# A change to a kernel

A Trainium2 kernel in Tile for eight cores. Each change is traced through the code before it is run; then its result is given, and at the end why.

## The inputs

From the reference program:

~~~python
kernel_name = 'mk_xattn_ffn_d1_seqx_r4_0c28ee'
~~~

The reference program's inputs, by name, type and shape, before any split over the cores:

~~~text
x: bfloat16 [8, 256, 256]
ctx_1024: bfloat16 [8, 256, 256]
L0_xattn_Wq: bfloat16 [256, 256]
L0_xattn_bq: bfloat16 [256]
L0_xattn_Wk: bfloat16 [256, 256]
L0_xattn_bk: bfloat16 [256]
L0_xattn_Wv: bfloat16 [256, 256]
L0_xattn_bv: bfloat16 [256]
L0_xattn_Wo: bfloat16 [256, 256]
L0_xattn_bo: bfloat16 [256]
L0_ffn_Wr: bfloat16 [8, 256]
L0_ffn_W1: bfloat16 [8, 1024, 256]
L0_ffn_b1: bfloat16 [8, 1024]
L0_ffn_W2: bfloat16 [8, 256, 1024]
L0_ffn_b2: bfloat16 [8, 256]
~~~

## The kernel

This version passes the check below.

~~~python
from concourse import mybir
from concourse.masks import make_identity
BF = mybir.dt.bfloat16
F32 = mybir.dt.float32
I32 = mybir.dt.int32
U32 = mybir.dt.uint32
A = mybir.AluOpType
AF = mybir.ActivationFunctionType
AX = mybir.AxisListType
E = mybir.EngineType
SAFE2 = 16.0 * 60.0 * 60.0
ALL = ("core_a", "core_b", "hbm")
def input_shard_spec():
    return {"x": (ALL, None, None), "ctx_1024": (ALL, None, None)}
def kernel(tc, ins, outs):
    nc = tc.nc
    out = outs[0]
    x = ins["x"][0]
    ctx = ins["ctx_1024"][0]
    Wq, Wk, Wv, Wo = (ins[f"L0_xattn_W{c}"][:, :] for c in "qkvo")
    bq, bv, bo = (ins[f"L0_xattn_b{c}"] for c in "qvo")
    Wr = ins["L0_ffn_Wr"][:, :]
    W1, b1 = ins["L0_ffn_W1"], ins["L0_ffn_b1"]
    W2, b2 = ins["L0_ffn_W2"], ins["L0_ffn_b2"]
    V, S, G, T = nc.vector, nc.scalar, nc.gpsimd, nc.tensor
    with (
        tc.sbuf_pool(name="const", bufs=1) as cp,
        tc.sbuf_pool(name="work", bufs=2) as wp,
        tc.psum_pool(name="ps", bufs=1) as pp,
        tc.manual_schedule(engines={E.PE, E.Activation, E.DVE, E.Pool}),
    ):
        BUFS = {"t": 3, "m": 1, "o": 1, "h": 2, "y": 1}
        def ps(tag, shape, dt, name):
            return pp.tile(shape, dt, name=name, tag=tag, bufs=BUFS[tag])
        ctxT = cp.tile([128, 2, 256], BF, name="ctxT")
        WvT = cp.tile([128, 2, 256], BF, name="WvT")
        WoT = cp.tile([128, 2, 256], BF, name="WoT")
        W1T = [cp.tile([128, 2, 1024], BF, name=f"W1T{e}") for e in range(8)]
        W2T = [cp.tile([128, 8, 256], BF, name=f"W2T{e}") for e in range(8)]
        xin = [cp.tile([128, 256], BF, name=f"xin{t}") for t in range(2)]
        Wqn = cp.tile([128, 2, 256], BF, name="Wqn")
        Wkn = cp.tile([128, 2, 256], BF, name="Wkn")
        Wrn = cp.tile([8, 256], BF, name="Wrn")
        b1n = cp.tile([64, 128], BF, name="b1n")
        b2n = cp.tile([8, 256], BF, name="b2n")
        bvo = cp.tile([1, 2, 256], BF, name="bvo")
        bpad = cp.tile([1, 16, 32], BF, name="bpad")
        ident = cp.tile([128, 128], BF, name="ident")
        r2 = "(t p) c -> p t c"
        S.dma_start(xin[0][:], x[0:128, :])
        S.dma_start(Wkn[:], Wk.rearrange(r2, p=128))
        S.dma_start(Wqn[:], Wq.rearrange(r2, p=128))
        nc.sync.dma_start_transpose(ctxT[:], ctx)
        nc.sync.dma_start_transpose(WvT[:], Wv)
        nc.sync.dma_start_transpose(WoT[:], Wo)
        for e in range(8):
            nc.sync.dma_start_transpose(W1T[e][:], W1[e])
            nc.sync.dma_start_transpose(W2T[e][:], W2[e])
        wz = cp.tile([128, 256], BF, name="wz")
        V.memset(wz[:], 0.0)
        make_identity(nc, ident[:])
        V.memset(bpad[:, :, 16:32], 0.0)
        G.dma_start(bpad[:, :, 0:16], bq[:].rearrange("(o h d) -> o h d", o=1, d=16))
        iota_i = cp.tile([128, 8], I32, name="iota_i")
        G.iota(iota_i[:], pattern=[[1, 8]], base=0, channel_multiplier=0)
        G.dma_start(xin[1][:], x[128:256, :])
        G.dma_start(bvo[:, 0, :], bv[:].unsqueeze(0))
        G.dma_start(bvo[:, 1, :], bo[:].unsqueeze(0))
        G.dma_start(Wrn[:], Wr)
        G.dma_start(b1n[:], b1[:, :].rearrange("e (t m) -> (e t) m", m=128))
        mhalf = cp.tile([128, 1], F32, name="mhalf")
        V.memset(mhalf[:], -0.5)
        ones = cp.tile([1, 256], BF, name="ones")
        V.memset(ones[:], 1.0)
        WkP = cp.tile([128, 2, 16, 32], BF, name="WkP")
        V.memset(WkP[:, :, :, 16:32], 0.0)
        WqP = cp.tile([128, 2, 16, 32], BF, name="WqP")
        V.memset(WqP[:, :, :, 16:32], 0.0)
        Vaug = cp.tile([128, 2, 16, 17], BF, name="Vaug")
        V.memset(Vaug[:, :, :, 16:17], 1.0)
        colones = cp.tile([128, 1], BF, name="colones")
        V.memset(colones[:], 1.0)
        blk = cp.tile([128, 4], BF, name="blk")
        V.memset(blk[:], 0.0)
        for j in range(4):
            V.memset(blk[32 * j : 32 * j + 32, j : j + 1], 1.0)
        identF = cp.tile([128, 128], F32, name="identF")
        V.tensor_copy(identF[:], ident[:])
        iota8 = cp.tile([128, 8], F32, name="iota8")
        V.tensor_copy(iota8[:], iota_i[:])
        dz = wp.tile([128, 1], F32, name="dz")
        S.copy(dz[:], mhalf[:])
        wu = ps("h", [128, 256], F32, "wu")
        def warm_pe(n):
            for _ in range(n):
                T.matmul(wu[:], wz[:, 0:128], wz[:], start=True, stop=True)
        warm_pe(14)
        def pad_tr(nat, nm):
            p = ps("t", [128, 2, 2, 128], BF, "p" + nm)
            for c in range(2):
                for o in range(2):
                    T.transpose(p[:, c, o, :], nat[:, o, c * 128 : c * 128 + 128], ident[:])
            return p
        def pad_copy(p, dst, c, eng):
            v = p[:, c].rearrange("p o (h d) -> p (o h) d", d=16)
            (eng.copy if eng is S else eng.tensor_copy)(dst[:, c, :, 0:16], v)
        def wslice(w, c, g):
            return w[:, c, 4 * g : 4 * g + 4, :].rearrange("p a b -> p (a b)")
        def q_mm(o, t, g, last=True):
            T.matmul(o, bpad[:, 4 * g : 4 * g + 4, :].rearrange("o a b -> o (a b)"), ones[:, 0:128], start=True, stop=False)
            for c in range(2):
                T.matmul(o, wslice(WqP, c, g), xnT[t][:, c, :], start=False, stop=(last and c == 1))
        def ln_stats(src, nm):
            st = wp.tile([128, 6], F32, name="st" + nm)
            mv = wp.tile([128, 2], F32, name="mv" + nm)
            ve = wp.tile([128, 1], F32, name="ve" + nm)
            rs = wp.tile([128, 1], F32, name="rs" + nm)
            V.bn_stats(st[:], src[:])
            V.bn_aggr(mv[:], st[:])
            V.tensor_scalar(ve[:], mv[:, 1:2], 1e-5, None, op0=A.add)
            G.tensor_tensor(rs[:], ve[:], mhalf[:], op=A.pow)
            return mv, rs
        def ln_apply(dst, src, mv, rs):
            V.tensor_scalar(dst[:], src[:], mv[:, 0:1], rs[:, 0:1], op0=A.subtract, op1=A.mult)
        KT = cp.tile([128, 4, 256], BF, name="KT")
        xnT = [cp.tile([128, 2, 128], BF, name=f"xnT{t}") for t in range(2)]
        QT = [cp.tile([128, 4, 128], BF, name=f"QT{t}") for t in range(2)]
        xn = [cp.tile([128, 256], BF, name=f"xn{t}") for t in range(2)]
        KS = cp.tile([128, 4, 256], BF, name="KS")
        QS = [cp.tile([128, 4, 128], BF, name=f"QS{t}") for t in range(2)]
        def k_mm(gp):
            kp = ps("ht"[gp], [128, 2, 256], F32, "kp")
            for i in range(2):
                for c in range(2):
                    T.matmul(kp[:, i, :], wslice(WkP, c, 2 * gp + i), ctxT[:, c, :], start=(c == 0), stop=(c == 1))
            return kp
        def x_tr(t):
            xp = ps("t", [128, 2, 128], BF, "xp")
            for c in range(2):
                T.transpose(xp[:, c, :], xn[t][:, c * 128 : c * 128 + 128], ident[:])
            return xp
        a0 = ln_stats(xin[0], "a0")
        pk = pad_tr(Wkn, "wk")
        pad_copy(pk, WkP, 0, V)
        pad_copy(pk, WkP, 1, S)
        ln_apply(xn[0], xin[0], *a0)
        a1 = ln_stats(xin[1], "a1")
        k0 = k_mm(0)
        S.copy(KT[:, 0:2, :], k0[:])
        pq = pad_tr(Wqn, "wq")
        xp0 = x_tr(0)
        pad_copy(pq, WqP, 0, V)
        V.tensor_copy(xnT[0][:], xp0[:])
        pad_copy(pq, WqP, 1, V)
        k1 = k_mm(1)
        S.copy(KT[:, 2:4, :], k1[:])
        G.tensor_tensor(KS[:], KT[:], KT[:], op=A.mult)
        def q_all(t):
            for gp, tag in enumerate("ym"):
                qp = ps(tag, [128, 2, 128], F32, f"qp{gp}")
                for i in range(2):
                    q_mm(qp[:, i, :], t, 2 * gp + i)
                V.tensor_copy(QT[t][:, 2 * gp : 2 * gp + 2, :], qp[:])
        q_all(0)
        PT = [cp.tile([128, 16, 2, 128], BF, name=f"PT{t}") for t in range(2)]
        Ops = [None, None]
        def st_mm(dst, n, q):
            g0, j = 2 * (n // 4), n % 4
            r = slice(32 * j, 32 * j + 32)
            for i in range(2):
                for k in range(2):
                    T.matmul(dst[:, i, k, :], KT[r, g0 + i, k * 128 : k * 128 + 128], q[r, i, :], start=True, stop=True)
        def st(t, n):
            g0 = 2 * (n // 4)
            tp = ps("t", [128, 2, 2, 128], F32, "tp")
            st_mm(tp, n, QT[t][:, g0 : g0 + 2, :])
            return tp
        def ex(t, n, tp):
            h0 = 8 * (n // 4) + n % 4
            return S.activation(PT[t][:, h0 : h0 + 5 : 4, :, :], tp[:], AF.Exp, scale=0.25)
        def pv(t, n):
            h0 = 8 * (n // 4) + n % 4
            for h in (h0, h0 + 4):
                for k in range(2):
                    T.matmul(Ops[t][:, h, 0:17], PT[t][:, h, k, :], Vaug[:, k, h, :], start=(k == 0), stop=(k == 1))
        def true_max_attention(t):
            negI = wp.tile([128, 128], BF, name="negI")
            V.tensor_scalar(negI[:], ident[:], -1.0, None, op0=A.mult)
            onerow = wp.tile([128, 128], BF, name="onerow")
            V.memset(onerow[:], 1.0)
            stg = wp.tile([128, 4, 128], BF, name="stg")
            V.memset(stg[:], 0.0)
            for gp in range(2):
                g0 = 2 * gp
                for j in range(4):
                    sp = ps("m", [128, 2, 256], F32, "sp")
                    r = slice(32 * j, 32 * j + 32)
                    for i in range(2):
                        T.matmul(sp[:, i, :], QT[t][r, g0 + i, :], KT[r, g0 + i, :], start=True, stop=True)
                    V.tensor_reduce(stg[:, g0 : g0 + 2, 32 * j], sp[:], axis=AX.X, op=A.max)
                mT = ps("y", [128, 2, 128], F32, "mT")
                for i in range(2):
                    T.matmul(mT[:, i, :], stg[:, g0 + i, :], negI[:], start=True, stop=True)
                ms = wp.tile([128, 2, 128], BF, name="ms")
                V.tensor_copy(ms[:], mT[:])
                for j in range(4):
                    tp = ps("y", [128, 2, 2, 128], F32, "tpm")
                    r = slice(32 * j, 32 * j + 32)
                    for i in range(2):
                        for k in range(2):
                            T.matmul(tp[:, i, k, :], KT[r, g0 + i, k * 128 : k * 128 + 128], QT[t][r, g0 + i, :], start=True, stop=False)
                            T.matmul(tp[:, i, k, :], onerow[r, :], ms[r, i, :], start=False, stop=True)
                    ex(t, 4 * gp + j, tp)
                    pv(t, 4 * gp + j)
        tps = {}
        def se(t, n):
            tps[t, n] = st(t, n)
            ex(t, n, tps[t, n])
        se(0, 0)
        for k in range(2):
            vp = ps("hy"[k], [128, 256], F32, "vp")
            for c in range(2):
                T.matmul(vp[:], ctxT[:, c, k * 128 : k * 128 + 128], WvT[:, c, :], start=(c == 0), stop=(c == 1))
            V.tensor_copy(Vaug[:, k, :, 0:16], vp[:].rearrange("p (h d) -> p h d", d=16))
        se(0, 1)
        ln_apply(xn[1], xin[1], *a1)
        se(0, 2)
        Ops[0] = ps("o", [128, 16, 32], F32, "Ops0")
        V.tensor_tensor(QS[0][:], QT[0][:], QT[0][:], op=A.mult)
        xp1 = ps("m", [128, 2, 128], BF, "xp1")
        for c in range(2):
            T.transpose(xp1[:, c, :], xn[1][:, c * 128 : c * 128 + 128], ident[:])
        V.tensor_copy(xnT[1][:], xp1[:])
        se(0, 3)
        pv(0, 0)
        q_all(1)
        V.tensor_tensor(QS[1][:], QT[1][:], QT[1][:], op=A.mult)
        se(0, 4)
        pv(0, 1)
        warm_pe(2)
        nrm = ps("m", [128, 4, 4, 4], F32, "nrm")
        for g in range(4):
            for k in range(2):
                T.matmul(nrm[:, k, g, :], KS[:, g, k * 128 : k * 128 + 128], blk[:], start=True, stop=True)
        for t in range(2):
            for g in range(4):
                T.matmul(nrm[:, 2 + t, g, :], QS[t][:, g, :], blk[:], start=True, stop=True)
        nm = wp.tile([128, 2], BF, name="nm")
        V.tensor_reduce(nm[:], nrm[:].rearrange("p (a b) g j -> p a (b g j)", a=2), axis=AX.X, op=A.max)
        se(0, 5)
        pv(0, 2)
        warm_pe(2)
        nt = ps("m", [1, 2, 128], F32, "nt")
        for i in range(2):
            T.matmul(nt[:, i, :], nm[:, i : i + 1], ident[:], start=True, stop=True)
        n2 = wp.tile([1, 2], F32, name="n2")
        V.tensor_reduce(n2[:], nt[:], axis=AX.X, op=A.max)
        bnd = wp.tile([1, 1], F32, name="bnd")
        V.tensor_tensor(bnd[:], n2[:, 0:1], n2[:, 1:2], op=A.mult)
        flag = wp.tile([1, 1], I32, name="flag")
        V.tensor_scalar(flag[:], bnd[:], SAFE2, None, op0=A.is_gt)
        se(0, 6)
        pv(0, 3)
        warm_pe(2)
        boX = cp.tile([1, 256], BF, name="boX")
        WrT = cp.tile([128, 2, 8], F32, name="WrT")
        b1T = cp.tile([128, 64], F32, name="b1T")
        cps = ps("h", [128, 2], F32, "cps")
        for c in range(2):
            T.matmul(cps[:, c : c + 1], bvo[:, 0, c * 128 : c * 128 + 128], ones[:, 0:1], start=True, stop=True)
        colb = wp.tile([128, 2], BF, name="colb")
        V.tensor_copy(colb[:], cps[:])
        wrp = ps("h", [128, 2, 8], BF, "wrp")
        for c in range(2):
            T.transpose(wrp[:, c, :], Wrn[:, c * 128 : c * 128 + 128], ident[0:8, 0:8])
        V.tensor_copy(WrT[:], wrp[:])
        se(0, 7)
        pv(0, 4)
        b1p = ps("m", [128, 64], BF, "b1p")
        T.transpose(b1p[:], b1n[:], ident[0:64, 0:64])
        V.tensor_copy(b1T[:], b1p[:])
        G.dma_start(b2n[:], b2[:, :])
        warm_pe(2)
        tps[1, 0] = st(1, 0)
        pv(0, 5)
        bop = ps("h", [1, 256], F32, "bop")
        T.matmul(bop[:], colb[:, 0:1], WoT[:, 0, :], start=True, stop=False)
        T.matmul(bop[:], colb[:, 1:2], WoT[:, 1, :], start=False, stop=False)
        T.matmul(bop[:], ones[:, 0:1], bvo[:, 1, :], start=False, stop=True)
        V.tensor_copy(boX[:], bop[:])
        tps[1, 1] = st(1, 1)
        pv(0, 6)
        pv(0, 7)
        unsafe = nc.values_load(flag[0:1, 0:1], min_val=0, max_val=1, engines=[E.PE, E.DVE, E.Activation])
        with tc.If(unsafe != 0):
            true_max_attention(0)
        x1 = [cp.tile([128, 256], F32, name=f"x1{t}") for t in range(2)]
        x2 = [cp.tile([128, 256], F32, name=f"x2{t}") for t in range(2)]
        x2T = [cp.tile([128, 2, 128], BF, name=f"x2T{t}") for t in range(2)]
        x2F = [cp.tile([128, 2, 128], F32, name=f"x2F{t}") for t in range(2)]
        wgt = [cp.tile([128, 8], F32, name=f"wgt{t}") for t in range(2)]
        acc = [cp.tile([128, 256], F32, name=f"acc{t}") for t in range(2)]
        OT = [cp.tile([128, 2, 128], BF, name=f"OT{t}") for t in range(2)]
        On = [cp.tile([128, 256], BF, name=f"On{t}") for t in range(2)]
        def tail_norm(t):
            rec = wp.tile([128, 16], F32, name="rec")
            V.reciprocal(rec[:], Ops[t][:, :, 16])
            V.tensor_tensor(
                On[t][:].rearrange("p (h d) -> p h d", d=16),
                Ops[t][:, :, 0:16],
                rec[:].unsqueeze(2).to_broadcast([128, 16, 16]),
                op=A.mult,
            )
        def tail_tr(t):
            op_ = ps("m", [128, 2, 128], BF, "op_")
            for c in range(2):
                T.transpose(op_[:, c, :], On[t][:, c * 128 : c * 128 + 128], ident[:])
            V.tensor_copy(OT[t][:], op_[:])
        def tail_wo(t):
            xo = ps("m", [128, 256], F32, "xo")
            T.matmul(xo[:], ones[:, 0:128], boX[:], start=True, stop=False)
            for c in range(2):
                T.matmul(xo[:], OT[t][:, c, :], WoT[:, c, :], start=False, stop=(c == 1))
            V.tensor_tensor(x1[t][:], xo[:], xin[t][:], op=A.add)
            return ln_stats(x1[t], f"b{t}")
        def tail_x2(t):
            xp = ps("m", [128, 2, 128], F32, "xp2")
            for c in range(2):
                T.transpose(xp[:, c, :], x2[t][:, c * 128 : c * 128 + 128], identF[:])
            V.tensor_copy(x2T[t][:], xp[:])
            V.tensor_copy(x2F[t][:], xp[:])
        def route_a(t):
            lg = ps("m", [128, 8], F32, "lg")
            for c in range(2):
                T.matmul(lg[:], x2F[t][:, c, :], WrT[:, c, :], start=(c == 0), stop=(c == 1))
            sc = wp.tile([128, 8], F32, name="sc")
            m8 = wp.tile([128, 8], F32, name="m8")
            i8 = wp.tile([128, 8], U32, name="i8")
            V.tensor_copy(sc[:], lg[:])
            V.max(m8[:], sc[:])
            V.max_index(i8[:], m8[:], sc[:])
            d = wp.tile([128, 1], F32, name="d")
            V.tensor_tensor(d[:], m8[:, 1:2], m8[:, 0:1], op=A.subtract)
            fi = wp.tile([128, 2], F32, name="fi")
            V.tensor_copy(fi[:], i8[:, 0:2])
            return d, fi
        def route_b(t, d, fi):
            th = wp.tile([128, 1], F32, name="th")
            S.activation(th[:], d[:], AF.Tanh, scale=0.5)
            w12 = wp.tile([128, 2], F32, name="w12")
            V.tensor_scalar(w12[:, 0:1], th[:], -0.5, 0.5, op0=A.mult, op1=A.add)
            V.tensor_scalar(w12[:, 1:2], th[:], 0.5, 0.5, op0=A.mult, op1=A.add)
            oh = wp.tile([128, 2, 8], F32, name="oh")
            for k in range(2):
                V.tensor_scalar(oh[:, k, :], iota8[:], fi[:, k : k + 1], w12[:, k : k + 1], op0=A.is_equal, op1=A.mult)
            V.tensor_tensor(wgt[t][:], oh[:, 0, :], oh[:, 1, :], op=A.add)
            wgb = wp.tile([128, 8], BF, name=f"wgb{t}")
            V.tensor_copy(wgb[:], wgt[t][:])
            return wgb
        def route_c(t, wgb):
            wTp = ps("m", [8, 128], BF, "wTp")
            T.transpose(wTp[:], wgb[:], ident[:])
            wT = wp.tile([8, 128], BF, name="wT")
            V.tensor_copy(wT[:], wTp[:])
            return wT
        def route_d(t, wT):
            b2p = ps("m", [128, 256], F32, "b2p")
            T.matmul(b2p[:], wT[:], b2n[:], start=True, stop=True)
            V.tensor_tensor(acc[t][:], b2p[:], x1[t][:], op=A.add)
        def s1(n):
            tps[1, n] = st(1, n)
        def e1(n):
            ex(1, n, tps[1, n])
        e1(0)
        e1(1)
        tail_norm(0)
        s1(2)
        e1(2)
        s1(3)
        e1(3)
        warm_pe(4)
        tail_tr(0)
        Ops[1] = ps("o", [128, 16, 32], F32, "Ops1")
        pv(1, 0)
        s1(4)
        e1(4)
        warm_pe(2)
        bq0 = tail_wo(0)
        pv(1, 1)
        s1(5)
        e1(5)
        pv(1, 2)
        warm_pe(2)
        s1(6)
        e1(6)
        pv(1, 3)
        warm_pe(3)
        s1(7)
        e1(7)
        ln_apply(x2[0], x1[0], *bq0)
        for n in range(4, 8):
            pv(1, n)
            warm_pe(2)
        with tc.If(unsafe != 0):
            true_max_attention(1)
        fin = [cp.tile([128, 256], BF, name=f"fin{t}") for t in range(2)]
        warm = wp.tile([128, 1], F32, name="warm")
        S.activation(warm[:], mhalf[:], AF.Gelu)
        def w1_half(t, e, hT, half):
            ph = ps("ht"[half], [128, 4, 128], F32, "ph")
            for i in range(4):
                m = 4 * half + i
                for c in range(2):
                    T.matmul(ph[:, i, :], W1T[e][:, c, m * 128 : m * 128 + 128], x2T[t][:, c, :], start=(c == 0), stop=(c == 1))
            if half == 0:
                for i in range(4):
                    S.activation(hT[:, i, :], ph[:, i, :], AF.Gelu, bias=b1T[:, e * 8 + i : e * 8 + i + 1])
            else:
                hb = wp.tile([128, 4, 128], F32, name="hb")
                V.tensor_tensor(hb[:], ph[:], b1T[:, e * 8 + 4 : e * 8 + 8].unsqueeze(2).to_broadcast([128, 4, 128]), op=A.add)
                S.activation(hT[:, 4:8, :], hb[:], AF.Gelu)
        def w2_mm(t, e, hT):
            py = ps("y", [128, 256], F32, "py")
            for m in range(8):
                T.matmul(py[:], hT[:, m, :], W2T[e][:, m, :], start=(m == 0), stop=(m == 7))
            return py
        def w2_acc(t, e, py, last):
            dst = fin if last else acc
            V.scalar_tensor_tensor(dst[t][:], py[:], wgt[t][:, e : e + 1], acc[t][:], op0=A.mult, op1=A.add)
        box = {}
        warm_pe(2)
        tail_x2(0)
        warm_pe(3)
        def f0():
            box["r0"] = route_a(0)
        def f1():
            box["wgb0"] = route_b(0, *box["r0"])
        def f2():
            tail_tr(1)
        def f3():
            box["wT0"] = route_c(0, box["wgb0"])
        def f4():
            box["b1"] = tail_wo(1)
        def f5():
            route_d(0, box["wT0"])
        def f6():
            ln_apply(x2[1], x1[1], *box["b1"])
        def f7():
            tail_x2(1)
        def f8():
            box["r1"] = route_a(1)
        def f9():
            box["wgb1"] = route_b(1, *box["r1"])
        def f10():
            box["wT1"] = route_c(1, box["wgb1"])
        def f11():
            route_d(1, box["wT1"])
        side = {
            (0, 0): [f0, lambda: tail_norm(1)],
            (0, 1): [f1, f2],
            (0, 2): [],
            (1, 0): [f3, f4],
            (1, 1): [f5],
            (1, 2): [],
            (2, 0): [f6],
            (2, 1): [f7],
            (3, 0): [f8],
            (3, 1): [f9],
            (4, 0): [f10],
            (4, 1): [f11],
        }
        order = [(0, 0), (0, 1), (0, 2), (0, 3), (1, 0), (1, 1), (1, 2), (1, 3), (0, 4), (0, 5), (1, 4), (0, 6), (0, 7), (1, 5), (1, 6), (1, 7)]
        hTs = []
        def run_w2(u):
            t, e = order[u]
            w2_acc(t, e, w2_mm(t, e, hTs[u]), e == 7)
        for u, (t, e) in enumerate(order):
            hTs.append(wp.tile([128, 8, 128], BF, name="hT", bufs=4))
            for half in range(2):
                w1_half(t, e, hTs[u], half)
                for f in side.get((u, half), ()):
                    f()
            if 1 <= u < 14:
                run_w2(u - 1)
        run_w2(13)
        run_w2(14)
        run_w2(15)
        every = [cp.tile([128, 8, 256], BF, name=f"every{t}") for t in range(2)]
        ov = out[:, :, :].rearrange("r (t p) h -> t p r h", p=128)
        for t in range(2):
            G.tensor_copy(every[t][:, 0, 0:8], fin[0][:, 0:8])
        with tc.collective(replica_groups=[list(range(8))], shared_outs=[every[0][:], every[1][:]], sems=2) as cc:
            for t in range(2):
                cc.remote_dma_broadcast_einops(every[t][:], fin[t][:], remote_sem=cc.sems[t], repeat="R p f -> S p R f")
                cc.wait_inc(cc.sems[t], 16, acquire=[every[t][:]])
                nc.sync.dma_start(ov[t], every[t][:])
~~~

## The check

Each version is built for the chip and then run in the instruction-level simulator with its race detector on. The run must end, and the outputs must be finite and agree with the reference within bounds. A version can fail by a data race, a semaphore race, a deadlock, NaN or inf, wrong values, a read of memory that it has not written, or a refusal by the build. The simulator fills memory that was never written with NaN and refuses most reads of bytes that still belong to an earlier tile. Tile gives a tile its slot at its first write; tiles of one tag take their slots in the order in which the code first writes them, while other ready work may be reordered; a deadlock over slots is found when the kernel is built.

## Change 1, to the kernel above

~~~diff
--- before.py
+++ after.py
@@ -45,6 +45,7 @@
         b2n = cp.tile([8, 256], BF, name="b2n")
         bvo = cp.tile([1, 2, 256], BF, name="bvo")
         bpad = cp.tile([1, 16, 32], BF, name="bpad")
+        bcol = cp.tile([128, 4], F32, name="bcol")
         ident = cp.tile([128, 128], BF, name="ident")
         r2 = "(t p) c -> p t c"
         S.dma_start(xin[0][:], x[0:128, :])
@@ -95,21 +96,22 @@
             for _ in range(n):
                 T.matmul(wu[:], wz[:, 0:128], wz[:], start=True, stop=True)
         warm_pe(14)
-        def pad_tr(nat, nm):
-            p = ps("t", [128, 2, 2, 128], BF, "p" + nm)
-            for c in range(2):
-                for o in range(2):
-                    T.transpose(p[:, c, o, :], nat[:, o, c * 128 : c * 128 + 128], ident[:])
+        bps = ps("m", [128, 4], F32, "bps")
+        for g in range(4):
+            T.matmul(bps[:, g : g + 1], bpad[:, 4 * g : 4 * g + 4, :].rearrange("o a b -> o (a b)"), ones[:, 0:1], start=True, stop=True)
+        def pad_tr(nat, c, tag):
+            p = ps(tag, [128, 2, 128], BF, "pw")
+            for o in range(2):
+                T.transpose(p[:, o, :], nat[:, o, c * 128 : c * 128 + 128], ident[:])
             return p
         def pad_copy(p, dst, c, eng):
-            v = p[:, c].rearrange("p o (h d) -> p (o h) d", d=16)
+            v = p[:].rearrange("p o (h d) -> p (o h) d", d=16)
             (eng.copy if eng is S else eng.tensor_copy)(dst[:, c, :, 0:16], v)
         def wslice(w, c, g):
             return w[:, c, 4 * g : 4 * g + 4, :].rearrange("p a b -> p (a b)")
-        def q_mm(o, t, g, last=True):
-            T.matmul(o, bpad[:, 4 * g : 4 * g + 4, :].rearrange("o a b -> o (a b)"), ones[:, 0:128], start=True, stop=False)
-            for c in range(2):
-                T.matmul(o, wslice(WqP, c, g), xnT[t][:, c, :], start=False, stop=(last and c == 1))
+        def q_mm(o, t, g):
+            for c in range(2):
+                T.matmul(o, wslice(WqP, c, g), xnT[t][:, c, :], start=(c == 0), stop=(c == 1))
         def ln_stats(src, nm):
             st = wp.tile([128, 6], F32, name="st" + nm)
             mv = wp.tile([128, 2], F32, name="mv" + nm)
@@ -140,18 +142,19 @@
                 T.transpose(xp[:, c, :], xn[t][:, c * 128 : c * 128 + 128], ident[:])
             return xp
         a0 = ln_stats(xin[0], "a0")
-        pk = pad_tr(Wkn, "wk")
-        pad_copy(pk, WkP, 0, V)
-        pad_copy(pk, WkP, 1, S)
+        pk = [pad_tr(Wkn, c, "t") for c in range(2)]
+        pad_copy(pk[0], WkP, 0, V)
+        pad_copy(pk[1], WkP, 1, S)
+        V.tensor_copy(bcol[:], bps[:])
         ln_apply(xn[0], xin[0], *a0)
         a1 = ln_stats(xin[1], "a1")
         k0 = k_mm(0)
         S.copy(KT[:, 0:2, :], k0[:])
-        pq = pad_tr(Wqn, "wq")
+        pq = [pad_tr(Wqn, c, "ty"[c]) for c in range(2)]
         xp0 = x_tr(0)
-        pad_copy(pq, WqP, 0, V)
+        pad_copy(pq[0], WqP, 0, V)
         V.tensor_copy(xnT[0][:], xp0[:])
-        pad_copy(pq, WqP, 1, V)
+        pad_copy(pq[1], WqP, 1, V)
         k1 = k_mm(1)
         S.copy(KT[:, 2:4, :], k1[:])
         G.tensor_tensor(KS[:], KT[:], KT[:], op=A.mult)
@@ -160,7 +163,9 @@
                 qp = ps(tag, [128, 2, 128], F32, f"qp{gp}")
                 for i in range(2):
                     q_mm(qp[:, i, :], t, 2 * gp + i)
-                V.tensor_copy(QT[t][:, 2 * gp : 2 * gp + 2, :], qp[:])
+                V.tensor_tensor(
+                    QT[t][:, 2 * gp : 2 * gp + 2, :], qp[:], bcol[:, 2 * gp : 2 * gp + 2].unsqueeze(2).to_broadcast([128, 2, 128]), op=A.add
+                )
         q_all(0)
         PT = [cp.tile([128, 16, 2, 128], BF, name=f"PT{t}") for t in range(2)]
         Ops = [None, None]
@@ -216,28 +221,36 @@
         def se(t, n):
             tps[t, n] = st(t, n)
             ex(t, n, tps[t, n])
-        se(0, 0)
+        def sts(t, *ns):
+            for n in ns:
+                tps[t, n] = st(t, n)
+        def exs(t, *ns):
+            for n in ns:
+                ex(t, n, tps[t, n])
+        sts(0, 0, 1)
+        exs(0, 0, 1)
         for k in range(2):
             vp = ps("hy"[k], [128, 256], F32, "vp")
             for c in range(2):
                 T.matmul(vp[:], ctxT[:, c, k * 128 : k * 128 + 128], WvT[:, c, :], start=(c == 0), stop=(c == 1))
             V.tensor_copy(Vaug[:, k, :, 0:16], vp[:].rearrange("p (h d) -> p h d", d=16))
-        se(0, 1)
         ln_apply(xn[1], xin[1], *a1)
-        se(0, 2)
+        sts(0, 2, 3)
+        exs(0, 2, 3)
         Ops[0] = ps("o", [128, 16, 32], F32, "Ops0")
-        V.tensor_tensor(QS[0][:], QT[0][:], QT[0][:], op=A.mult)
         xp1 = ps("m", [128, 2, 128], BF, "xp1")
         for c in range(2):
             T.transpose(xp1[:, c, :], xn[1][:, c * 128 : c * 128 + 128], ident[:])
         V.tensor_copy(xnT[1][:], xp1[:])
-        se(0, 3)
         pv(0, 0)
+        warm_pe(2)
         q_all(1)
+        V.tensor_tensor(QS[0][:], QT[0][:], QT[0][:], op=A.mult)
         V.tensor_tensor(QS[1][:], QT[1][:], QT[1][:], op=A.mult)
-        se(0, 4)
+        sts(0, 4, 5)
+        exs(0, 4, 5)
         pv(0, 1)
-        warm_pe(2)
+        pv(0, 2)
         nrm = ps("m", [128, 4, 4, 4], F32, "nrm")
         for g in range(4):
             for k in range(2):
@@ -247,9 +260,8 @@
                 T.matmul(nrm[:, 2 + t, g, :], QS[t][:, g, :], blk[:], start=True, stop=True)
         nm = wp.tile([128, 2], BF, name="nm")
         V.tensor_reduce(nm[:], nrm[:].rearrange("p (a b) g j -> p a (b g j)", a=2), axis=AX.X, op=A.max)
-        se(0, 5)
-        pv(0, 2)
-        warm_pe(2)
+        sts(0, 6, 7)
+        exs(0, 6, 7)
         nt = ps("m", [1, 2, 128], F32, "nt")
         for i in range(2):
             T.matmul(nt[:, i, :], nm[:, i : i + 1], ident[:], start=True, stop=True)
@@ -259,10 +271,11 @@
         V.tensor_tensor(bnd[:], n2[:, 0:1], n2[:, 1:2], op=A.mult)
         flag = wp.tile([1, 1], I32, name="flag")
         V.tensor_scalar(flag[:], bnd[:], SAFE2, None, op0=A.is_gt)
-        se(0, 6)
         pv(0, 3)
+        pv(0, 4)
         warm_pe(2)
         boX = cp.tile([1, 256], BF, name="boX")
+        xb = [cp.tile([128, 256], F32, name=f"xb{t}") for t in range(2)]
         WrT = cp.tile([128, 2, 8], F32, name="WrT")
         b1T = cp.tile([128, 64], F32, name="b1T")
         cps = ps("h", [128, 2], F32, "cps")
@@ -270,26 +283,26 @@
             T.matmul(cps[:, c : c + 1], bvo[:, 0, c * 128 : c * 128 + 128], ones[:, 0:1], start=True, stop=True)
         colb = wp.tile([128, 2], BF, name="colb")
         V.tensor_copy(colb[:], cps[:])
-        wrp = ps("h", [128, 2, 8], BF, "wrp")
+        wrp = ps("y", [128, 2, 8], BF, "wrp")
         for c in range(2):
             T.transpose(wrp[:, c, :], Wrn[:, c * 128 : c * 128 + 128], ident[0:8, 0:8])
         V.tensor_copy(WrT[:], wrp[:])
-        se(0, 7)
-        pv(0, 4)
-        b1p = ps("m", [128, 64], BF, "b1p")
-        T.transpose(b1p[:], b1n[:], ident[0:64, 0:64])
-        V.tensor_copy(b1T[:], b1p[:])
-        G.dma_start(b2n[:], b2[:, :])
-        warm_pe(2)
-        tps[1, 0] = st(1, 0)
-        pv(0, 5)
+        sts(1, 0)
         bop = ps("h", [1, 256], F32, "bop")
         T.matmul(bop[:], colb[:, 0:1], WoT[:, 0, :], start=True, stop=False)
         T.matmul(bop[:], colb[:, 1:2], WoT[:, 1, :], start=False, stop=False)
         T.matmul(bop[:], ones[:, 0:1], bvo[:, 1, :], start=False, stop=True)
         V.tensor_copy(boX[:], bop[:])
-        tps[1, 1] = st(1, 1)
+        pv(0, 5)
+        b1p = ps("m", [128, 64], BF, "b1p")
+        T.transpose(b1p[:], b1n[:], ident[0:64, 0:64])
+        V.tensor_copy(b1T[:], b1p[:])
+        G.dma_start(b2n[:], b2[:, :])
+        sts(1, 1)
         pv(0, 6)
+        bob = ps("y", [128, 256], F32, "bob")
+        T.matmul(bob[:], ones[:, 0:128], boX[:], start=True, stop=True)
+        V.tensor_tensor(xb[0][:], bob[:], xin[0][:], op=A.add)
         pv(0, 7)
         unsafe = nc.values_load(flag[0:1, 0:1], min_val=0, max_val=1, engines=[E.PE, E.DVE, E.Activation])
         with tc.If(unsafe != 0):
@@ -318,10 +331,9 @@
             V.tensor_copy(OT[t][:], op_[:])
         def tail_wo(t):
             xo = ps("m", [128, 256], F32, "xo")
-            T.matmul(xo[:], ones[:, 0:128], boX[:], start=True, stop=False)
-            for c in range(2):
-                T.matmul(xo[:], OT[t][:, c, :], WoT[:, c, :], start=False, stop=(c == 1))
-            V.tensor_tensor(x1[t][:], xo[:], xin[t][:], op=A.add)
+            for c in range(2):
+                T.matmul(xo[:], OT[t][:, c, :], WoT[:, c, :], start=(c == 0), stop=(c == 1))
+            V.tensor_tensor(x1[t][:], xo[:], xb[t][:], op=A.add)
             return ln_stats(x1[t], f"b{t}")
         def tail_x2(t):
             xp = ps("m", [128, 2, 128], F32, "xp2")
@@ -371,36 +383,33 @@
             tps[1, n] = st(1, n)
         def e1(n):
             ex(1, n, tps[1, n])
-        e1(0)
-        e1(1)
+        exs(1, 0, 1)
         tail_norm(0)
-        s1(2)
-        e1(2)
-        s1(3)
-        e1(3)
-        warm_pe(4)
+        V.tensor_tensor(xb[1][:], bob[:], xin[1][:], op=A.add)
+        sts(1, 2, 3)
+        exs(1, 2, 3)
+        warm_pe(2)
         tail_tr(0)
+        sts(1, 4)
+        exs(1, 4)
+        bq0 = tail_wo(0)
         Ops[1] = ps("o", [128, 16, 32], F32, "Ops1")
         pv(1, 0)
-        s1(4)
-        e1(4)
-        warm_pe(2)
-        bq0 = tail_wo(0)
         pv(1, 1)
-        s1(5)
-        e1(5)
+        sts(1, 5, 6)
+        exs(1, 5, 6)
         pv(1, 2)
-        warm_pe(2)
-        s1(6)
-        e1(6)
         pv(1, 3)
-        warm_pe(3)
-        s1(7)
-        e1(7)
+        warm_pe(2)
+        sts(1, 7)
+        exs(1, 7)
+        pv(1, 4)
+        warm_pe(2)
+        pv(1, 5)
+        warm_pe(2)
+        pv(1, 6)
         ln_apply(x2[0], x1[0], *bq0)
-        for n in range(4, 8):
-            pv(1, n)
-            warm_pe(2)
+        pv(1, 7)
         with tc.If(unsafe != 0):
             true_max_attention(1)
         fin = [cp.tile([128, 256], BF, name=f"fin{t}") for t in range(2)]
~~~

### Trace

Step 1. The hunks in order.
- `bcol` [128,4] F32 is added to the const pool.
- `bps` (tag "m", one slot) gets four one-column matmuls. `pad_tr` makes one [128,2,128] tile per `c` with a tag argument. `q_mm` loses its bias matmul.
- `pk` becomes two "t" tiles, and `bcol` is copied from `bps`. `pq` takes tags "t" and "y".
- `q_all` evacuates with an add of broadcast `bcol`.
- `sts` and `exs` pair the scores. `QS[0]` moves after `q_all(1)`.
- `xb` is new, and `wrp` moves from "h" to "y". `bop` and `b1p` change places. `bob` is a new "y" tile, read into `xb[0]`.
- `tail_wo` drops the bias matmul and adds `xb[t]`.
- After the first `If`, `xb[1]` is computed from `bob`. The second tile's schedule is regrouped.

Step 2. `bps`: who writes its operands, and is its slot free? `bpad` columns 0:16 come from a `G.dma_start` and columns 16:32 from a memset. `ones` is memset before. Both are traced before the matmuls. `bps` is the first tile of tag "m". Its only reader is `V.tensor_copy(bcol[:], bps[:])`, which precedes `q_all(0)`, whose `qp1` is the next "m" tile. Each matmul contracts one partition and writes column g with all 128 rows, with start and stop set. No sum spans two of them, so clearing the bank's bits between them costs nothing. Closed by the `bcol` copy.

Step 3. The bias through `bcol`: is it the same number? Column g, row 32j+d holds bq of head 4g+j at d, or 0 for d of 16 and over. `qp[:, i, :]` is group 2gp+i, and `bcol[:, 2 * gp : 2 * gp + 2]` broadcast along 128 gives column 2gp+i. The shapes [128,2,128] agree. One input is PSUM and the other SBUF, which is within the one-PSUM-input rule for VectorE. `q_mm` now starts at c == 0, so its first matmul overwrites. Values match.

Step 4. The split padding: does a slot run short? Tag "t" has 3 slots: `pk[0]`, `pk[1]`, `pq[0]`, then `xp0` in the slot of `pk[0]`, then `k1` in that of `pk[1]`. V and S copy both `pk` tiles before anything that depends on `xp0`. `pq[1]` is the first "y" tile. It is read by `pad_copy(pq[1], WqP, 1, V)` before `qp0` of `q_all(0)` needs "y". `p[:]` is [128,2,128], and its rearrange to (o h) d gives 16 heads of 16, as the target slice has. Nothing blocks.

Step 5. Tag "t" under the paired scores. `k1` frees after its ScalarE copy. `sts(0, 0, 1)` takes two slots, `exs` frees them, and `sts(0, 2, 3)` follows. At most two are open at once, against three slots. At the first `If`, `tps[1, 0]` and `tps[1, 1]` are open. `true_max_attention` uses only "m" and "y" plus `Ops[t]`, so "t" is not touched there.

Step 6. Tag "h", 2 slots. `wu` keeps one, because `warm_pe` writes it to the end. The other passes through `k0`, `vp`, `cps`, `bop`, and each is evacuated before the next in code. `cps` is read into `colb` before `bop`. That closes.

Step 7. Tag "m" up to the `If`: `bps`, `qp1`, `xp1`, `qp1` again, `nrm`, `nt`, `b1p`. `xp1` is copied to `xnT[1]` before `q_all(1)`. `QS[0]` and `QS[1]` are both written before the `nrm` matmuls. `b1p` is copied into `b1T` before the `If`. No "m" tile stays open across the branch.

Step 8. Tag "y", one slot (`"y": 1`): `pq[1]`, `qp0`, `vp` for k = 1, `qp0` of tile 1, `wrp`, `bob`. Up to `wrp` each has its last reader before the next first write. `bob` has two readers: `V.tensor_tensor(xb[0][:], bob[:], xin[0][:], op=A.add)` before the `If`, and `V.tensor_tensor(xb[1][:], bob[:], xin[1][:], op=A.add)` after `exs(1, 0, 1)` and `tail_norm(0)`, which is after the `If`. Does a "y" tile get its first write in between?

Step 9. Yes. Between the two readers stands `with tc.If(unsafe != 0): true_max_attention(0)`. Its body, at gp = 0 after four `sp` tiles, has `mT = ps("y", [128, 2, 128], F32, "mT")` followed by `T.matmul(mT[:, i, :], ...)`. Then come four `tpm` tiles in "y", and the same again at gp = 1. The only slot of "y" still belongs to `bob`, which is released when all its accessors are done, the `xb[1]` add included.

Step 10. Can the second reader run first? The kernel is under `manual_schedule` for PE, Activation, DVE and Pool, so the DVE takes its instructions in written order. An `If` block is also a discrete unit with which outside instructions are not interleaved. Inside the branch the DVE has `V.tensor_copy(ms[:], mT[:])`, which needs the `mT` matmul. That matmul needs the slot of `bob`, the slot needs the `xb[1]` add, and the add stands behind the branch on the same DVE. The cycle is PE waiting for DVE and DVE waiting for PE.

Step 11. Does it vanish because the inputs keep `unsafe` at 0? Slots are given when the kernel is built, and the body of the `If` is scheduled whether or not it is taken at run time. The slot request of `mT` is therefore made at build with no release that can come before it. The second `If` has no such tile: by then `bob` has had its last read.

Step 12. Could this appear instead as a read of bytes owned by another tile? That would need `mT` to take the slot before the last read of `bob`. The release depends on every accessor, so the allocation waits rather than takes it.

Step 13. The remaining places. `tail_wo(0)` reads `xb[0]`, written before the `If`. `tail_wo(1)` reads `xb[1]`, written long before `f4`. `Ops[1]` comes after `tail_norm(0)`, the last reader of `Ops[0]`. Removing `bo` from `xo` and adding it through `xb` keeps the sum. `pv(1, n)` follows each `exs`. No further fault shows.

Step 14. Weighing. One fault is found, and it lies on every schedule: a one-slot "y" tile is held across a branch whose body needs that slot. It should be met at build, before any value is computed. The forecast is a deadlock over slots.

Verdict before the run: it deadlocks (chance of passing: 4 in 100).

### Result

The version deadlocked.

~~~text
concourse.bass_interp.DeadlockException: Deadlock detected!
Tile mT_502 (needed by I-479, BassTileConditionalBlock from kernel.py::308) is waiting for a slot of tag 'y' of pool 'ps' (bufs=1); all of that tag's slots are held by bob_460.
If the tiles on a line above must be live at the same time, raise bufs= for their tag or give some of them another tag.
Core 0, ins I-656, InstActivation from kernel.py::185 deadlocked waiting for instruction I-479, BassTileConditionalBlock from kernel.py::308 to start in instruction I-656
Core 0, ins I-657, InstActivation from kernel.py::185 deadlocked waiting for instruction I-656, InstActivation from kernel.py::185 to start in instruction I-657
Core 0, ins I-659, InstReciprocal from kernel.py::320 deadlocked waiting for instruction I-532, InstMatmult from kernel.py::190 to complete in instruction I-659
Core 0, ins I-659, InstReciprocal from kernel.py::320 deadlocked waiting for instruction I-639, InstMatmult from kernel.py::190 to complete in instruction I-659
Core 0, ins I-659, InstReciprocal from kernel.py::320 deadlocked waiting for instruction I-
~~~

## Trying a fix

Steps 8 to 10 found it. In the message, mT_502 is the branch's "y" tile, I-479 is the If block that needs it, and bob_460 holds the single slot (bufs=1) for the later xb[1] add. That add must precede the If. The message is cut.

~~~diff
--- before.py
+++ after.py
@@ -304,4 +304,5 @@
         T.matmul(bob[:], ones[:, 0:128], boX[:], start=True, stop=True)
         V.tensor_tensor(xb[0][:], bob[:], xin[0][:], op=A.add)
+        V.tensor_tensor(xb[1][:], bob[:], xin[1][:], op=A.add)
         pv(0, 7)
         unsafe = nc.values_load(flag[0:1, 0:1], min_val=0, max_val=1, engines=[E.PE, E.DVE, E.Activation])
@@ -386,5 +387,4 @@
         exs(1, 0, 1)
         tail_norm(0)
-        V.tensor_tensor(xb[1][:], bob[:], xin[1][:], op=A.add)
         sts(1, 2, 3)
         exs(1, 2, 3)
~~~

Both readers of bob now precede the If, so its slot can be released before mT asks for it. The add keeps its operands: xin[1] is loaded long before, and xb[1] is in the const pool, so no slot is added. Only two open "t" tiles cross the branch, and its body uses no "t". The remaining risk is a second fault in the regrouped scores that the build error hid; recounting the tags shows none. Chance of passing: 91 in 100.

The patched version passed the check.

The run confirms that the build and the check accept both `xb` adds ahead of the first `If`; it does not show the patched version on a chip, where it was not run. The patch cures the fault and keeps every part of the change except the late place of the `xb[1]` add. By the code, `bob` in tag "h" should also do, untested, since the branch writes no "h" tile; the add has to precede the `If` only while `bob` stays in the one slot of "y".

## Why change 1 failed

A tile that needs a slot of a full tag waits until a holder's last accessor is done, and here the accessor stood behind the block that waited. The message shows the wait and the holder; that a slot is released only after every accessor is Tile's rule; the order comes from the code, where `tc.manual_schedule` names DVE among its engines. In the starting kernel every "y" tile written before the branch had its last read before it, so the body always found the slot free.

On a chip. The build stops while the instructions are being ordered, so no program exists and nothing reaches a chip.

The trace in hindsight. Step 9 decided it: it set the two readers of `bob` on either side of a branch that writes `mT`; step 10 closed the cycle through the DVE's written order. Step 6 is wrong in a detail: the last `warm_pe` stands before the FFN loop, so `wu` does not keep its "h" slot to the end, and the list of "h" tiles there leaves out the `ph` tiles of half 0. The failing run bears out step 11, that the branch body claims its slot at build, and step 12, that `mT` waits rather than takes the slot. The trace named no second fault, and the passing run showed none. The patched version keeps `bcol`, the split padding and the regrouped scores unchanged.

To carry over. When a change lets a pool tile be used again after a conditional block, look inside the block's body for tiles of the same tag and count them against the slots that the tiles held across the block leave free, even if the branch is not expected to run.
